# Masked multi-head attention, int8-quantised linear layer and residual on trn2

A Trainium2 kernel in Tile, and a series of changes to it. Each change is traced through the code, then its result is given.

The kernel walks 32 groups (8 batches of 4 blocks of 128 channels) in 512 steps, 16 slots per group, after a lead-in of 9 steps, and interleaves several stages of neighbouring groups in each slot. TensorE computes projections, the products for the row maxima, scores, the value product, denominators, transposes and the linear layer; ScalarE takes the exponentials and copies; VectorE and Pool do reductions, splits, sums and casts. The attention output is normalised, quantised per row, transposed by `turn`, multiplied by the weights in `linear`, and added to `x`. Single-buffered tags such as `"job"`, `"xr"`, `"o"` and `"wq"` pass one slot from tile to tile, so a new tile waits until all accesses to the old one are done. `tc.manual_schedule` names PE, DVE, Activation and Pool, which therefore keep the order of the code, while the loads and stores issued with `nc.sync` are not in that list.

## The reference

~~~python
import numpy as np
import jax
import jax.numpy as jnp
def _softmax(x, axis=-1):
    return jax.nn.softmax(x, axis=axis)
def _gelu(x):
    return jax.nn.gelu(x, approximate=True)
def _silu(x):
    return jax.nn.silu(x)
def _sigmoid(x):
    return jax.nn.sigmoid(x)
def _layernorm(x, axis=-1, eps=1e-05):
    m = jnp.mean(x, axis=axis, keepdims=True)
    v = jnp.var(x, axis=axis, keepdims=True)
    return (x - m) / jnp.sqrt(v + eps)
def _scatter_add(tgt, idx, src, axis=0):
    return tgt.at[idx].add(src)
def _segment_sum(src, seg, n):
    return jax.ops.segment_sum(src, seg, n)
kernel_name = 'mk_adaln_ffn_d1_seqx_r2_d1fd78'
def setup_inputs(seed: int=0):
    np.random.seed(seed)
    _w = jnp.asarray
    def _rec_inputs():
        import jax
        import jax.numpy as jnp
        _rk = jax.random.key(seed)
        x = 7.22e-05 + 1 * jax.random.normal(jax.random.fold_in(_rk, 1), (8, 512, 1024), jnp.float32)
        _lenS = 512 - jax.random.randint(jax.random.fold_in(_rk, 7), (8,), 0, max(1, 512 // 4) + 1, jnp.int32)
        _lenS2 = 512 - jax.random.randint(jax.random.fold_in(_rk, 8), (8,), 0, max(1, 512 // 4) + 1, jnp.int32)
        cond_2048 = jax.random.bernoulli(jax.random.fold_in(_rk, 11), 0.8975, (8, 1024)).astype(jnp.float32)
        return (x, cond_2048)
    x, cond_2048 = _rec_inputs()
    def _L0_cond_setup():
        import jax, jax.numpy as jnp
        import numpy as np
        import math
        D_MODEL = 512
        NUM_HEAD = 16
        NEG_INF = -1e+30
        key = jax.random.key(seed)
        k_x, k_m, k_q, k_k, k_v = jax.random.split(key, 5)
        B, C, T = (4, D_MODEL, 1024)
        x = jax.random.normal(k_x, (B, C, T), dtype=jnp.float32)
        mask = (jax.random.uniform(k_m, (B, T)) < 0.9).astype(jnp.float32)
        limit = math.sqrt(6.0 / (C + C))
        Wq = jax.random.uniform(k_q, (C, C), minval=-limit, maxval=limit, dtype=jnp.float32)
        Wk = jax.random.uniform(k_k, (C, C), minval=-limit, maxval=limit, dtype=jnp.float32)
        Wv = jax.random.uniform(k_v, (C, C), minval=-limit, maxval=limit, dtype=jnp.float32)
        b = jnp.zeros((1,), dtype=jnp.float32)
        return {'x': x, 'mask': mask, 'Wq': Wq, 'Wk': Wk, 'Wv': Wv, 'b': b}
    _L0_cond_all = _L0_cond_setup()
    _L0_cond_in = {k: v for k, v in _L0_cond_all.items() if k in ('Wq', 'Wk', 'Wv', 'b')}
    del _L0_cond_all
    def _L0_ffn_setup():
        import jax, jax.numpy as jnp
        import numpy as np
        EPS = 1e-07
        def per_token_quant_int8(x, eps=EPS):
            absmax = jnp.max(jnp.abs(x), axis=-1, keepdims=True)
            scale = jnp.maximum(absmax, eps) / 127.0
            q = jnp.clip(jnp.round(x / scale), -128, 127).astype(jnp.int8)
            return (q, scale)
        key = jax.random.key(seed)
        k1, k2, k3, k4 = jax.random.split(key, 4)
        B, S, IN, OUT = (4, 2048, 1024, 1024)
        x = jax.random.normal(k1, (B, S, IN), dtype=jnp.float32)
        weight = jax.random.randint(k2, (OUT, IN), -127, 128, dtype=jnp.int32).astype(jnp.int8)
        w_scale = jax.random.uniform(k3, (OUT, 1), dtype=jnp.float32) * 0.01 + 0.0001
        bias = jax.random.normal(k4, (OUT,), dtype=jnp.float32)
        return {'x': x, 'weight': weight, 'w_scale': w_scale, 'bias': bias}
    _L0_ffn_all = _L0_ffn_setup()
    _L0_ffn_in = {k: v for k, v in _L0_ffn_all.items() if k in ('weight', 'w_scale', 'bias')}
    del _L0_ffn_all
    return {'x': x, 'cond_2048': cond_2048, 'L0_cond_Wq': _L0_cond_in['Wq'], 'L0_cond_Wk': _L0_cond_in['Wk'], 'L0_cond_Wv': _L0_cond_in['Wv'], 'L0_cond_b': _L0_cond_in['b'], 'L0_ffn_weight': _L0_ffn_in['weight'], 'L0_ffn_w_scale': _L0_ffn_in['w_scale'], 'L0_ffn_bias': _L0_ffn_in['bias']}
def reference(x, cond_2048, L0_cond_Wq, L0_cond_Wk, L0_cond_Wv, L0_cond_b, L0_ffn_weight, L0_ffn_w_scale, L0_ffn_bias):
    import jax
    import jax.numpy as jnp
    def _L0_cond_ref(x, mask, Wq, Wk, Wv, b):
        import jax, jax.numpy as jnp
        import numpy as np
        import math
        D_MODEL = 512
        NUM_HEAD = 16
        NEG_INF = -1e+30
        B, C, T = x.shape
        H = NUM_HEAD
        Dh = C // H
        def proj(W):
            y = jnp.einsum('oc,bct->bto', W, x)
            return y.reshape(B, T, H, Dh).transpose(0, 2, 1, 3)
        Q, K, V = (proj(Wq), proj(Wk), proj(Wv))
        att = jnp.einsum('bhqd,bhkd->bhqk', Q, K) * (1.0 / math.sqrt(Dh))
        att = att + b[0]
        m = mask[:, None, None, :]
        att = att * m + (1.0 - m) * NEG_INF
        att = jax.nn.softmax(att, axis=-1)
        y = jnp.einsum('bhqk,bhkd->bhqd', att, V)
        y = y.transpose(0, 2, 1, 3).reshape(B, T, C)
        return y.transpose(0, 2, 1)
    def _L0_ffn_ref(x, weight, w_scale, bias):
        import jax, jax.numpy as jnp
        import numpy as np
        EPS = 1e-07
        def per_token_quant_int8(x, eps=EPS):
            absmax = jnp.max(jnp.abs(x), axis=-1, keepdims=True)
            scale = jnp.maximum(absmax, eps) / 127.0
            q = jnp.clip(jnp.round(x / scale), -128, 127).astype(jnp.int8)
            return (q, scale)
        q, in_scale = per_token_quant_int8(x)
        acc = jnp.einsum('bsk,nk->bsn', q, weight, preferred_element_type=jnp.int32)
        out = acc.astype(jnp.float32) * in_scale * w_scale[:, 0] + bias
        return out.astype(jnp.float16)
    x = x + _L0_ffn_ref(_L0_cond_ref(x, cond_2048, L0_cond_Wq, L0_cond_Wk, L0_cond_Wv, L0_cond_b), L0_ffn_weight, L0_ffn_w_scale, L0_ffn_bias)
    return x
_drawn_inputs = setup_inputs
def setup_inputs(seed=0):
    import zlib
    import numpy as np
    out = dict(_drawn_inputs(seed))
    spreads = {}
    factors = {}
    for name, (base, spread) in spreads.items():
        noise = np.random.default_rng([zlib.crc32(name.encode()), seed]).standard_normal(out[name].shape)
        drawn = base * np.exp(spread * noise) if base else spread * noise
        out[name] = jnp.asarray(drawn.astype(out[name].dtype))
    for name, factor in factors.items():
        out[name] = (out[name] * factor).astype(out[name].dtype)
    return out
~~~

## The kernel

This version passes the check below.

~~~python
import math
from contextlib import ExitStack
import concourse.bass as bass
import concourse.tile as tile
from concourse import mybir
from concourse.masks import make_identity
from concourse._compat import with_exitstack
F32 = mybir.dt.float32
F16 = mybir.dt.float16
BF = mybir.dt.bfloat16
I8 = mybir.dt.int8
I32 = mybir.dt.int32
F32R = mybir.dt.float32r
AF = mybir.ActivationFunctionType
ALU = mybir.AluOpType
AX = mybir.AxisListType
PSUM = bass.MemoryType.PSUM
P = 128
DH = 32
HG = P // DH
HALF = 512
NEG = 1e30
HIGH = 3.0e38
ROUND = 12582912.0
EPS = 1e-7
@with_exitstack
def kernel_body(
    ctx: ExitStack,
    tc: tile.TileContext,
    x: bass.AP,
    cond: bass.AP,
    condT: bass.AP,
    wqT: bass.AP,
    wkT: bass.AP,
    wvT: bass.AP,
    att_b: bass.AP,
    w8T: bass.AP,
    w_scale: bass.AP,
    bias: bass.AP,
    out: bass.AP,
):
    nc = tc.nc
    B, C, T = x.shape
    N = out.shape[2]
    NG = C // P
    NT = T // P
    NH = T // HALF
    HN = HALF // P
    n_groups = B * NG
    n_halves = n_groups * NH
    n_steps = n_halves * NT
    SG = NH * NT
    UH = HG * HN
    last = n_groups - 1
    SCALE = 1.0 / math.sqrt(DH)
    const = ctx.enter_context(tc.tile_pool(name="const", bufs=1))
    xpool = ctx.enter_context(tc.tile_pool(name="x", bufs=5))
    mpool = ctx.enter_context(tc.tile_pool(name="mask", bufs=2))
    qkpool = ctx.enter_context(tc.tile_pool(name="qk", bufs=2))
    stack = ctx.enter_context(tc.tile_pool(name="stack", bufs=4))
    epool = ctx.enter_context(tc.tile_pool(name="e", bufs=3))
    small = ctx.enter_context(tc.tile_pool(name="small", bufs=2))
    work = ctx.enter_context(tc.tile_pool(name="work", bufs=1))
    ps_s = ctx.enter_context(tc.tile_pool(name="ps_s", bufs=2, space=PSUM))
    ps_m = ctx.enter_context(tc.tile_pool(name="ps_m", bufs=1, space=PSUM))
    ps_av = ctx.enter_context(tc.tile_pool(name="ps_av", bufs=1, space=PSUM))
    ps_job = ctx.enter_context(tc.tile_pool(name="ps_job", bufs=1, space=PSUM))
    early = [True]
    def bank(name, dtype=F32, shape=(P, HALF)):
        return ps_job.tile(list(shape), dtype, tag="job", name=name)
    x_sb = {}
    def load_x(b, c):
        x_sb[b, c] = xpool.tile([P, T], F32, tag="x", name=f"x_{b}_{c}")
        nc.sync.dma_start(x_sb[b, c], x[b, c * P : (c + 1) * P, :])
    w_qk = {}
    def load_w(i, which):
        cols = slice(i % NG * P, (i % NG + 1) * P)
        name, src = (("wq", wqT), ("wk", wkT))[which]
        w = const.tile([P, NG, P], F32, tag=name, name=f"{name}_{i}")
        nc.sync.dma_start(w, src[:, cols].rearrange("(c p) o -> p c o", p=P))
        w_qk[i, which] = w
    wv_sb = const.tile([P, NG, C], F32, tag="wv", name="wv")
    load_w(0, 1)
    load_x(0, 0)
    load_x(0, 1)
    load_w(0, 0)
    load_x(0, 2)
    load_x(0, 3)
    nb = const.tile([P, 1], F32, tag="nb", name="nb")
    nc.sync.dma_start(nb, att_b[0].partition_broadcast(P))
    cT = const.tile([P, B, NT], F32, tag="cT", name="cT")
    nc.sync.dma_start(cT, condT)
    nc.vector.tensor_scalar(nb, nb, NEG, None, ALU.add)
    ident = const.tile([P, P], BF, tag="ident", name="ident")
    make_identity(nc, ident)
    ones_b = const.tile([P, P], BF, tag="ones_b", name="ones_b")
    nc.gpsimd.memset(ones_b, 1.0)
    ones_f = const.tile([P, DH], F32, tag="ones_f", name="ones_f")
    nc.gpsimd.memset(ones_f, 1.0)
    rounding = const.tile([P, 2], F32, tag="rounding", name="rounding")
    nc.gpsimd.memset(rounding[:, 0:1], ROUND)
    nc.gpsimd.memset(rounding[:, 1:2], -ROUND)
    parts = []
    for a in range(2):
        part = const.tile([P, HN, HG, DH], BF, tag=f"part{a}", name=f"part{a}")
        nc.gpsimd.memset(part, 0.0)
        parts.append(part)
    w8_sb = const.tile([P, NT, N], BF, tag="w8", name="w8_sb")
    ws_sb = const.tile([P, N], F32, tag="ws", name="ws_sb")
    bias_sb = const.tile([P, N], F32, tag="bias", name="bias_sb")
    def load_ffn(k):
        if k == 0:
            nc.sync.dma_start(ws_sb, w_scale[0].partition_broadcast(P))
            nc.sync.dma_start(bias_sb, bias[0].partition_broadcast(P))
        w8 = work.tile([P, N // 4], I32, tag=("o", "o16")[k % 2], name=f"w8raw_{k}")
        nc.sync.dma_start(w8, w8T[k * P : (k + 1) * P, :])
        casts.append(lambda: nc.gpsimd.tensor_copy(w8_sb[:, k, :], w8.bitcast(I8)))
    masks = {}
    def load_mask(b):
        raw = work.tile([P, T], F32, tag="xr", name=f"mask_{b}")
        nc.sync.dma_start(raw, cond[b].partition_broadcast(P))
        masks[b] = raw
    def prepare_mask(b, step):
        if step == 0:
            raw = masks[b]
            top = mpool.tile([P, 1], F32, tag="top", name=f"top_{b}")
            nc.vector.tensor_reduce(top, raw, AX.X, ALU.max)
            less = mpool.tile([P, 1], F32, tag="less", name=f"less_{b}")
            nc.vector.tensor_scalar(less, top, -1.0, None, ALU.mult)
            kbias = mpool.tile([P, NT], F32, tag="kbias", name=f"kbias_{b}")
            row = mpool.tile([P, T], BF, tag="row", name=f"row_{b}")
            masks[b] = row, top, kbias, raw, less
        elif step == 1:
            _, _, kbias, raw, less = masks[b]
            nc.scalar.activation(raw, raw, AF.Identity, bias=less)
            nc.scalar.activation(kbias, cT[:, b, :], AF.Identity, bias=less)
        else:
            row, _, kbias, raw, _ = masks[b]
            nc.scalar.activation(row, raw, AF.Copy, scale=nb)
            nc.scalar.activation(kbias, kbias, AF.Copy, scale=nb)
    full = {}
    splits = {}
    def project(i, which, h, part):
        b, g = divmod(i, NG)
        name = "qk"[which]
        w = w_qk[i, which]
        cols = slice(h * HALF, (h + 1) * HALF)
        if part == 0:
            jobs[name] = bank(f"{name}ps_{i}_{h}")
        acc = jobs[name]
        for c in range(part * NG // 2, (part + 1) * NG // 2):
            nc.tensor.matmul(acc, w[:, c, :], x_sb[b, c][:, cols], start=(c == 0), stop=(c == NG - 1))
        if part == 0:
            return
        if h == 0:
            high = work.tile([P, T], F32R, tag=f"{name}h", name=f"{name}h_{i}")
            low = work.tile([P, T], F32R, tag=f"{name}l", name=f"{name}l_{i}")
            splits[i, which] = high, low
        high, low = splits[i, which]
        f = qkpool.tile([P, HALF], F32, tag=f"{name}{h}", name=f"{name}f_{i}_{h}")
        full[i, which, h] = f
        top = masks[b][1]
        for dst in (high[:, cols], f):
            if which == 0:
                nc.scalar.activation(dst, acc, AF.Copy, scale=top)
            else:
                nc.scalar.copy(dst, acc)
        def rest():
            if which == 0:
                nc.vector.scalar_tensor_tensor(
                    low[:, cols], acc, top, high[:, cols].bitcast(F32), ALU.mult, ALU.subtract
                )
            else:
                nc.vector.tensor_tensor(
                    low[:, cols], acc, high[:, cols].bitcast(F32), ALU.subtract
                )
        later.append(rest)
    def first_projections():
        pair = ps_s.tile([P, NH, HALF], F32, tag="s", name="kps_0")
        accs = [(1, 0, pair[:, 0, :]), (1, 1, pair[:, 1, :]), (0, 0, bank("qps_0"))]
        for c in range(NG):
            for which, h, acc in accs:
                nc.tensor.matmul(
                    acc,
                    w_qk[0, which][:, c, :],
                    x_sb[0, c][:, h * HALF : (h + 1) * HALF],
                    start=(c == 0),
                    stop=(c == NG - 1),
                )
        top = masks[0][1]
        for which in (1, 0):
            name = "qk"[which]
            high = work.tile([P, T], F32R, tag=f"{name}h", name=f"{name}h_0")
            low = work.tile([P, T], F32R, tag=f"{name}l", name=f"{name}l_0")
            splits[0, which] = high, low
        for which, h, acc in accs:
            name = "qk"[which]
            f = qkpool.tile([P, HALF], F32, tag=f"{name}{h}", name=f"{name}f_0_{h}")
            full[0, which, h] = f
            if which == 0:
                nc.scalar.activation(f, acc, AF.Copy, scale=top)
            elif h == 0:
                nc.vector.tensor_copy(f, acc)
            else:
                nc.scalar.copy(f, acc)
        for which, h, acc in accs:
            cols = slice(h * HALF, (h + 1) * HALF)
            high, low = splits[0, which]
            nc.scalar.copy(high[:, cols], full[0, which, h])
            nc.gpsimd.tensor_tensor(
                low[:, cols], full[0, which, h], high[:, cols].bitcast(F32), ALU.subtract
            )
    v_sb = {}
    def project_v(i, h, part):
        b, g = divmod(i, NG)
        HK = NT // 2
        if part == 0:
            jobs["v"] = bank(f"vps_{i}_{h}", shape=(P, HK, P))
        if h == 0 and part == 0:
            v_sb[i] = work.tile([P, NT, P], F32, tag="v", name=f"v_{i}", bufs=2)
        acc = jobs["v"]
        for t in range(part * HK // 2, (part + 1) * HK // 2):
            k = h * HK + t
            for c in range(NG):
                nc.tensor.matmul(
                    acc[:, t, :],
                    x_sb[b, c][:, k * P : (k + 1) * P],
                    wv_sb[:, c, g * P : (g + 1) * P],
                    start=(c == 0),
                    stop=(c == NG - 1),
                )
        if part == 1:
            nc.scalar.copy(v_sb[i][:, h * HK : (h + 1) * HK, :], acc)
    stacks = {}
    def stack_tile(i, j, which):
        stacks[i, j, which] = stack.tile(
            [P, T], F32R, tag="qk"[which], name=f"{'qk'[which]}s_{i}_{j}"
        )
    def stack_head(i, j, which):
        order = ((0, 0, 1, 1), (0, 1, 0, 1))[which]
        high_low = splits[i, which]
        if (i, j, which) not in stacks:
            stack_tile(i, j, which)
        s = stacks[i, j, which]
        for a, part in enumerate(order):
            nc.sync.dma_start(
                s[a * DH : (a + 1) * DH, :].bitcast(F32),
                high_low[part][j * DH : (j + 1) * DH, :].bitcast(F32),
            )
    tops = {}
    def maxima_bank(k):
        pool, tag = (ps_s, "s") if early[0] and k % 3 else (ps_m, "m")
        return pool.tile([P, NH, HALF], F32, tag=tag, name=f"mps_{k}")
    def maxima(k):
        X, u = divmod(k, UH)
        i, h = divmod(X, NH)
        j, n = divmod(u, HN)
        q, kk = stacks[i, j, 0], stacks[i, j, 1]
        if u == 0:
            tops[X] = small.tile([P, HN, HG], F32, tag="tops", name=f"tops_{X}")
        acc = maxima_bank(k)
        n0 = h * HN + n
        for a in range(NH):
            nc.tensor.matmul(
                acc[:, a, :],
                q[:, n0 * P : (n0 + 1) * P],
                kk[:, a * HALF : (a + 1) * HALF],
                start=True,
                stop=True,
            )
        take_maxima(k, acc, X, j, n)
    def first_maxima(k):
        if k == 0:
            tops[0] = small.tile([P, HN, HG], F32, tag="tops", name="tops_0")
        n = k // 2
        accs = [maxima_bank(k + j) for j in range(2)]
        for a in range(NH):
            for j in range(2):
                r = slice(j * DH, (j + 1) * DH)
                nc.tensor.matmul(
                    accs[j][:, a, :],
                    full[0, 0, 0][r, n * P : (n + 1) * P],
                    full[0, 1, a][r, :],
                    start=True,
                    stop=True,
                )
        for j in range(2):
            take_maxima(k + j, accs[j], 0, j, n)
    def take_maxima(k, acc, X, j, n):
        row = masks[X // NH // NG][0]
        rest = work.tile([P, T], BF, tag="rest", name=f"rest_{k}")
        nc.vector.tensor_tensor_reduce(
            out=rest,
            in0=acc.rearrange("p h t -> p (h t)"),
            in1=row,
            scale=-1.0,
            scalar=HIGH,
            op0=ALU.add,
            op1=ALU.min,
            accum_out=tops[X][:, n, j : j + 1],
        )
    shifts = {}
    def split_tops(X):
        left = tops.pop(X)
        part = parts[X % 2]
        for s in range(3):
            piece = part[:, :, :, s]
            nc.gpsimd.tensor_copy(piece, left)
            if s < 2:
                nc.gpsimd.tensor_tensor(left, left, piece, ALU.subtract)
    def place_tops(X):
        tr = bank(f"trps_{X}", BF, (P, HN, P))
        for n in range(HN):
            nc.tensor.transpose(tr[:, n, :], parts[X % 2][:, n].rearrange("p j r -> p (j r)"), ident)
        shifts[X] = small.tile([P, HN, P], BF, tag="shift", name=f"shift_{X}")
        nc.vector.tensor_copy(shifts[X], tr)
    exps = {}
    sums = {}
    def scores(s):
        X, kc = divmod(s, NT)
        i, h = divmod(X, NH)
        kbias = masks[i // NG][2]
        q = full[i, 0, h]
        kh, k0 = divmod(kc, HN)
        k = full[i, 1, kh]
        shift = shifts[X].rearrange("p n t -> p (n t)")
        accs = [ps_s.tile([P, 2, HALF], F32, tag="s", name=f"sps_{s}_{a}") for a in range(2)]
        for j in range(HG):
            r = slice(j * DH, (j + 1) * DH)
            nc.tensor.matmul(
                accs[j // 2][:, j % 2, :], ones_b[r, :], shift[r, :], start=True, stop=False
            )
        for j in range(HG):
            r = slice(j * DH, (j + 1) * DH)
            nc.tensor.matmul(
                accs[j // 2][:, j % 2, :],
                k[r, k0 * P : (k0 + 1) * P],
                q[r, :],
                start=False,
                stop=True,
            )
        e = epool.tile([P, HG, HALF], F32, tag="e", name=f"e_{s}")
        for a, acc in enumerate(accs):
            nc.scalar.activation(
                e[:, 2 * a : 2 * a + 2, :], acc, AF.Exp, bias=kbias[:, kc : kc + 1], scale=SCALE
            )
        exps[s] = e
    def add_up(s):
        X, kc = divmod(s, NT)
        if kc == 0 or X == n_halves - 1:
            return
        if kc == 1:
            sums[X] = work.tile([P, HG, HALF], F32, tag="sum", name=f"sum_{X}", bufs=2)
        other = exps[s - 1] if kc == 1 else sums[X]
        nc.gpsimd.tensor_tensor(sums[X], other, exps[s], ALU.add)
    accs_av = {}
    ys = {}
    def product(s):
        X, kc = divmod(s, NT)
        i, h = divmod(X, NH)
        if kc == 0:
            accs_av[X] = ps_av.tile([P, HALF], F32, tag="av", name=f"av_{X}")
        for j in range(HG):
            r = slice(j * DH, (j + 1) * DH)
            nc.tensor.matmul(
                accs_av[X][r, :],
                v_sb[i][:, kc, r],
                exps[s][:, j, :],
                start=(kc == 0),
                stop=(kc == NT - 1),
            )
        if kc == NT - 1:
            if h == 0:
                ys[i] = work.tile([P, T], F32, tag="y", name=f"y_{i}", bufs=2)
            nc.scalar.copy(ys[i][:, h * HALF : (h + 1) * HALF], accs_av.pop(X))
    dens = {}
    def add_rows(acc, term, start, stop):
        for j in range(HG):
            nc.tensor.matmul(
                acc[j * DH : (j + 1) * DH, :], ones_f, term[:, j, :], start=start, stop=stop
            )
    def take_denominators(X, acc):
        dens[X] = work.tile([P, HALF], F32, tag="den", name=f"den_{X}")
        nc.vector.tensor_copy(dens[X], acc)
    def denominators(X):
        acc = bank(f"dps_{X}")
        add_rows(acc, sums.pop(X), True, True)
        take_denominators(X, acc)
    last_sum = []
    def last_denominators(s):
        kc = s % NT
        if kc == 0:
            last_sum.append(ps_m.tile([P, HALF], F32, tag="m", name="dps_last"))
        add_rows(last_sum[0], exps[s], kc == 0, kc == NT - 1)
        if kc == NT - 1:
            take_denominators(n_halves - 1, last_sum[0])
    def normalise(X, step):
        i, h = divmod(X, NH)
        d = dens[X]
        if step < HN:
            piece = d[:, step * P : (step + 1) * P]
            nc.vector.reciprocal(piece, piece)
        else:
            y = ys[i][:, h * HALF : (h + 1) * HALF]
            nc.vector.tensor_tensor(y, y, d, ALU.mult)
    quants = {}
    def largest(i, h=None):
        y = ys[i] if h is None else ys[i][:, h * HALF : (h + 1) * HALF]
        top = small.tile([P, 1], F32, tag=f"top{h or 0}", name=f"ytop_{i}_{h or 0}")
        nc.vector.tensor_reduce(top, y, AX.X, ALU.max, apply_absolute_value=True)
        return top
    def find_scale(i, top):
        scale = small.tile([P, 1], F32, tag="scale", name=f"scale_{i}")
        nc.vector.tensor_scalar(scale, top, EPS, 1.0 / 127.0, ALU.max, ALU.mult)
        inv = small.tile([P, 1], F32, tag="inv", name=f"inv_{i}")
        nc.vector.reciprocal(inv, scale)
        qt = work.tile([P, T], BF, tag="qt", name=f"qt_{i}")
        quants[i] = inv, scale, qt
    def round_y(i, step, cols=slice(0, T)):
        inv, _, qt = quants[i]
        y = ys[i][:, cols]
        if step == 0:
            nc.scalar.activation(y, y, AF.Identity, bias=rounding[:, 0:1], scale=inv)
        else:
            nc.scalar.activation(qt[:, cols], y, AF.Identity, bias=rounding[:, 1:2])
    def quantise(i, step):
        if step == 0:
            find_scale(i, largest(i))
        else:
            round_y(i, step - 1)
    outs = {}
    def turn(i, pieces=1):
        _, scale, qt = quants.pop(i)
        tr = bank(f"qtps_{i}", BF, (P, NT, P))
        qT = work.tile([P, NT, P], BF, tag="qT", name=f"qT_{i}")
        def rest(ks):
            nc.vector.tensor_scalar(qT[:, ks, :], tr[:, ks, :], -128.0, 127.0, ALU.max, ALU.min)
        for a in range(pieces):
            ks = slice(a * NT // pieces, (a + 1) * NT // pieces)
            for k in range(ks.start, ks.stop):
                nc.tensor.transpose(tr[:, k, :], qt[:, k * P : (k + 1) * P], ident)
            later.append(lambda ks=ks: rest(ks))
        outs[i] = qT, scale
    def linear(i, h):
        b, g = divmod(i, NG)
        if h == 0:
            xr = work.tile([P, T], F32, tag="xr", name=f"xr_{i}")
            nc.sync.dma_start(xr, x[b, g * P : (g + 1) * P, :])
            o = work.tile([P, N], F32, tag="o", name=f"o_{i}")
            o16 = work.tile([P, N], F16, tag="o16", name=f"o16_{i}")
            outs[i] += xr, o, o16
        qT, scale, xr, o, o16 = outs[i]
        cols = slice(h * HALF, (h + 1) * HALF)
        acc = bank(f"fps_{i}_{h}")
        for k in range(NT):
            nc.tensor.matmul(acc, qT[:, k, :], w8_sb[:, k, cols], start=(k == 0), stop=(k == NT - 1))
        def rest():
            nc.vector.scalar_tensor_tensor(
                o[:, cols], acc, scale, ws_sb[:, cols], ALU.mult, ALU.mult
            )
        def finish():
            engine = nc.vector if i == last else nc.gpsimd
            engine.tensor_tensor(o16[:, cols], o[:, cols], bias_sb[:, cols], ALU.add)
            engine.tensor_tensor(o[:, cols], o16[:, cols], xr[:, cols], ALU.add)
            if i == last:
                nc.sync.dma_start(out[b, g * P : (g + 1) * P, cols], o[:, cols])
            elif h == NH - 1:
                nc.sync.dma_start(out[b, g * P : (g + 1) * P, :], o)
        later.append(rest)
        finishes.append(finish)
    ctx.enter_context(
        tc.manual_schedule(
            engines={
                mybir.EngineType.PE,
                mybir.EngineType.DVE,
                mybir.EngineType.Activation,
                mybir.EngineType.Pool,
            }
        )
    )
    jobs = {}
    later = []
    casts = []
    finishes = []
    def flush(items):
        while items:
            items.pop(0)()
    LEAD = 1
    FIRST = -NT - LEAD
    FIRST_ROWS = 4
    def group(i):
        return 0 <= i < n_groups
    def half(X):
        return 0 <= X < n_halves
    def before_units(i, slot):
        if slot == 2 and group(i - 1):
            denominators(2 * i - 1)
        if slot == 10 and group(i):
            denominators(2 * i)
        if slot in (7, 15):
            X = 2 * i + (1 if slot == 7 else 2)
            if half(X):
                place_tops(X)
    def between_units(i, slot):
        if slot in (13, 14) and group(i + 2):
            project(i + 2, 0, 0, slot - 13)
        if slot in (0, 1) and group(i + 1):
            project(i + 1, 0, 1, slot)
        if 2 <= slot < 6 and group(i + 1):
            h, part = divmod(slot - 2, 2)
            project(i + 1, 1, h, part)
        if i < 0:
            if slot in (7, 8):
                project(0, 0, 1, slot - 7)
            if 9 <= slot < 13:
                h, part = divmod(slot - 9, 2)
                project_v(0, h, part)
        elif 8 <= slot < 12 and group(i + 1):
            h, part = divmod(slot - 8, 2)
            project_v(i + 1, h, part)
        slots = (2, 4) if i == last else (6, 12)
        if slot in slots and group(i - 2):
            linear(i - 2, slots.index(slot))
        if i == last:
            if slot == 12:
                turn(i - 1)
            if slot in (13, 14):
                linear(i - 1, slot - 13)
    def after_units(i, slot):
        if 2 <= slot < 6 and group(i - 1):
            normalise(2 * i - 1, slot - 2)
        if slot == 8 and group(i - 1):
            normalise(2 * i - 1, 4)
        if 10 <= slot < 14 and group(i):
            normalise(2 * i, slot - 10)
        if slot == 0 and group(i - 1):
            normalise(2 * i - 2, 4)
        if slot == 14 and i == last:
            normalise(2 * i, 4)
        if 9 <= slot <= 11 and group(i - 1):
            quantise(i - 1, slot - 9)
        if i < 0 and slot in (7, 8):
            which = 8 - slot
            if which == 0:
                load_w(1, 0)
            for j in range(HG):
                stack_tile(0, j, which)
            for j in (2, 3, 0, 1):
                stack_head(0, j, which)
            if which == 0:
                load_w(1, 1)
        if group(i + 1) and i >= 0:
            if slot in (1, 2, 4, 6):
                stack_head(i + 1, (slot + 1) // 2 if slot > 1 else 0, 0)
            if slot in (5, 6):
                stack_head(i + 1, slot - 5, 1)
                if slot == 6:
                    stack_head(i + 1, 2, 1)
                    stack_head(i + 1, 3, 1)
        if group(i + 1):
            b, g = divmod(i + 1, NG)
            if slot in (2, 6) and group(i + 2):
                load_w(i + 2, slot // 6)
            if g == NG - 2 and slot == 13 and b + 1 < B:
                load_mask(b + 1)
            if g == NG - 1 and b + 1 < B:
                if slot < 3:
                    prepare_mask(b + 1, slot)
                if slot == 7:
                    load_x(b + 1, 0)
                if slot == 11:
                    for c in range(1, NG):
                        load_x(b + 1, c)
    load_mask(0)
    nc.sync.dma_start(wv_sb, wvT.rearrange("(c p) o -> p c o", p=P))
    for step in range(3):
        prepare_mask(0, step)
    first_projections()
    for s in range(FIRST, n_steps):
        i, slot = divmod(s, SG)
        if s == 0:
            early[0] = False
        if s >= 0:
            scores(s)
        k = 2 * (s - FIRST)
        units = k < n_halves * UH
        rows = s < FIRST + FIRST_ROWS
        late = s % NT == NT - 1 and s >= -1
        if late and units:
            maxima(k)
        if s >= 1:
            product(s - 1)
            if s > n_steps - NT:
                last_denominators(s - 1)
        if late and half((s + 1) // NT):
            split_tops((s + 1) // NT)
        if slot in (10, 13) or i == last:
            flush(finishes)
        if slot in (2, 4, 10, 12):
            flush(casts)
        if late and s >= 1:
            add_up(s - 1)
        if s >= 0 and s % NT != NT - 2:
            add_up(s)
        before_units(i, slot)
        if rows:
            first_maxima(k)
        elif units and not late:
            maxima(k)
        between_units(i, slot)
        if units and not rows:
            maxima(k + 1)
        if slot == 15 and group(i - 1) and i < last:
            turn(i - 1)
        flush(later)
        after_units(i, slot)
        if i in (0, 1) and slot in (0, 2, 8, 10):
            load_ffn(i * HG + (0, 2, 8, 10).index(slot))
    product(n_steps - 1)
    last_denominators(n_steps - 1)
    tops_y = [largest(last, 0)]
    flush(finishes)
    for step in range(5):
        normalise(2 * last + 1, step)
    tops_y.append(largest(last, 1))
    nc.vector.tensor_tensor(tops_y[0], tops_y[0], tops_y[1], ALU.max)
    find_scale(last, tops_y[0])
    for h in range(NH):
        for step in range(2):
            round_y(last, step, slice(h * HALF, (h + 1) * HALF))
    turn(last, NH)
    flush(later)
    for h in range(NH):
        linear(last, h)
        flush(later)
        flush(finishes)
def kernel(
    x,
    cond_2048,
    L0_cond_Wq,
    L0_cond_Wk,
    L0_cond_Wv,
    L0_cond_b,
    L0_ffn_weight,
    L0_ffn_w_scale,
    L0_ffn_bias,
):
    import numpy as np
    import concourse.bacc as bacc
    from concourse.bass_utils import run_bass_kernel_spmd as run
    x = np.asarray(x)
    cond = np.asarray(cond_2048)
    B, C, T = x.shape
    n_out = np.asarray(L0_ffn_weight).shape[0]
    ins = {
        "x": x,
        "cond": cond,
        "condT": cond.reshape(B, T // P, P).transpose(2, 0, 1),
        "wqT": np.asarray(L0_cond_Wq).T,
        "wkT": np.asarray(L0_cond_Wk).T,
        "wvT": np.asarray(L0_cond_Wv).T,
        "att_b": np.asarray(L0_cond_b).reshape(1, 1),
        "w8T": np.ascontiguousarray(np.asarray(L0_ffn_weight).T).view(np.int32),
        "w_scale": np.asarray(L0_ffn_w_scale).reshape(1, n_out),
        "bias": np.asarray(L0_ffn_bias).reshape(1, n_out),
    }
    nc = bacc.Bacc("TRN2", target_bir_lowering=False, num_devices=1)
    arrays, args = {}, []
    for name, a in ins.items():
        a = np.ascontiguousarray(a)
        arrays[f"in_{name}"] = a
        args.append(
            nc.dram_tensor(
                f"in_{name}", a.shape, mybir.dt.from_np(a.dtype), kind="ExternalInput"
            ).ap()
        )
    args.append(nc.dram_tensor("out_0", (B, C, n_out), F32, kind="ExternalOutput").ap())
    with tile.TileContext(nc) as tc:
        kernel_body(tc, *args)
    r = run(nc, [arrays], core_ids=[0])
    return r.results[0]["out_0"]
~~~

## The check

Each version is built for the chip and then run in the instruction-level simulator with its race detector on. The run must end, and the outputs must be finite and agree with the reference within bounds. A version can fail by a data race (a PSUM bank conflict among them), a semaphore race, a deadlock, NaN or inf, wrong values, a read of memory that it has not written, or a refusal by the build. The simulator fills memory that was never written with NaN and refuses most reads of bytes that still belong to an earlier tile. Tile gives a tile its slot at its first write; tiles of one tag take their slots in the order in which the code first writes them, while other ready work may be reordered; a deadlock over slots is found when the kernel is built.

## Change 1, to the kernel above

~~~diff
--- before.py
+++ after.py
@@ -108,13 +108,13 @@
     w8_sb = const.tile([P, NT, N], BF, tag="w8", name="w8_sb")
     ws_sb = const.tile([P, N], F32, tag="ws", name="ws_sb")
     bias_sb = const.tile([P, N], F32, tag="bias", name="bias_sb")
-    def load_ffn(k):
-        if k == 0:
-            nc.sync.dma_start(ws_sb, w_scale[0].partition_broadcast(P))
-            nc.sync.dma_start(bias_sb, bias[0].partition_broadcast(P))
-        w8 = work.tile([P, N // 4], I32, tag=("o", "o16")[k % 2], name=f"w8raw_{k}")
-        nc.sync.dma_start(w8, w8T[k * P : (k + 1) * P, :])
-        casts.append(lambda: nc.gpsimd.tensor_copy(w8_sb[:, k, :], w8.bitcast(I8)))
+    def load_ffn():
+        nc.sync.dma_start(ws_sb, w_scale[0].partition_broadcast(P))
+        nc.sync.dma_start(bias_sb, bias[0].partition_broadcast(P))
+        for k in range(NT):
+            w8 = work.tile([P, N // 4], I32, tag=("o", "o16")[k % 2], name=f"w8raw_{k}")
+            nc.sync.dma_start(w8, w8T[k * P : (k + 1) * P, :])
+            nc.gpsimd.tensor_copy(w8_sb[:, k, :], w8.bitcast(I8))
     masks = {}
     def load_mask(b):
         raw = work.tile([P, T], F32, tag="xr", name=f"mask_{b}")
@@ -480,7 +480,6 @@
     )
     jobs = {}
     later = []
-    casts = []
     finishes = []
     def flush(items):
         while items:
@@ -539,16 +538,13 @@
             normalise(2 * i, 4)
         if 9 <= slot <= 11 and group(i - 1):
             quantise(i - 1, slot - 9)
-        if i < 0 and slot in (7, 8):
-            which = 8 - slot
-            if which == 0:
-                load_w(1, 0)
+        if i < 0 and slot == 8:
             for j in range(HG):
-                stack_tile(0, j, which)
+                stack_tile(0, j, 0)
+                stack_tile(0, j, 1)
             for j in (2, 3, 0, 1):
-                stack_head(0, j, which)
-            if which == 0:
-                load_w(1, 1)
+                stack_head(0, j, 1)
+                stack_head(0, j, 0)
         if group(i + 1) and i >= 0:
             if slot in (1, 2, 4, 6):
                 stack_head(i + 1, (slot + 1) // 2 if slot > 1 else 0, 0)
@@ -559,8 +555,8 @@
                     stack_head(i + 1, 3, 1)
         if group(i + 1):
             b, g = divmod(i + 1, NG)
-            if slot in (2, 6) and group(i + 2):
-                load_w(i + 2, slot // 6)
+            if group(i + 2) and (slot in (2, 6) if i >= 0 else slot in (9, 10)):
+                load_w(i + 2, slot // 6 if i >= 0 else slot - 9)
             if g == NG - 2 and slot == 13 and b + 1 < B:
                 load_mask(b + 1)
             if g == NG - 1 and b + 1 < B:
@@ -596,8 +592,6 @@
             split_tops((s + 1) // NT)
         if slot in (10, 13) or i == last:
             flush(finishes)
-        if slot in (2, 4, 10, 12):
-            flush(casts)
         if late and s >= 1:
             add_up(s - 1)
         if s >= 0 and s % NT != NT - 2:
@@ -614,8 +608,8 @@
             turn(i - 1)
         flush(later)
         after_units(i, slot)
-        if i in (0, 1) and slot in (0, 2, 8, 10):
-            load_ffn(i * HG + (0, 2, 8, 10).index(slot))
+        if s == FIRST + 3:
+            load_ffn()
     product(n_steps - 1)
     last_denominators(n_steps - 1)
     tops_y = [largest(last, 0)]
~~~

The change gathers the eight `w8raw_{k}` loads and their casts into one `load_ffn()` call at `s == FIRST + 3`, issues group 0's stack copies together at slot 8, and moves group 1's `load_w`. Two things are to be checked: whether each `"o"`/`"o16"` slot is released by its Pool cast before the next load fills it, and whether `splits[0, 0]` and `splits[0, 1]` are complete before `stack_head` copies them.

`FIRST` is -9, so `load_ffn()` runs at `s` = -6, which is `i` = -1, slot 10. Pool `work` has `bufs=1`: `w8raw_0`, 2, 4, 6 share the one `"o"` slot and 1, 3, 5, 7 the one `"o16"` slot. Each tile has one writer, its load, and one reader, the cast traced right behind it. Load k+2 waits for cast k, and cast k waits only for load k and for Pool work traced before it. Pool keeps the casts in code order, so the chain only runs forward. `o_0` is first written by `linear(0, 0)` at `i` = 2, slot 6, after the cast of `w8raw_6`.

`first_projections` writes both halves of `splits[0, 1]` and the first half of `splits[0, 0]`. The second half comes from `project(0, 0, 1, part)` at slots 7 and 8: ScalarE fills `high`, and `flush(later)` traces the `low` subtraction before `after_units`. All 32 stack copies at slot 8 therefore follow every write in code order and wait for it.

`load_w(1, 0)` at slot 9 follows the last read of `wq_0` at slot 8 and precedes `project(1, 0, 0, 0)` at slot 13.

Verdict: it passes the check.

Result: the version passed the check.

## Change 2, on top of change 1

~~~diff
--- before.py
+++ after.py
@@ -247,6 +247,7 @@
                 s[a * DH : (a + 1) * DH, :].bitcast(F32),
                 high_low[part][j * DH : (j + 1) * DH, :].bitcast(F32),
             )
+        stacks[i, j, which] = s
     tops = {}
     def maxima_bank(k):
         pool, tag = (ps_s, "s") if early[0] and k % 3 else (ps_m, "m")
@@ -440,15 +441,14 @@
             for k in range(ks.start, ks.stop):
                 nc.tensor.transpose(tr[:, k, :], qt[:, k * P : (k + 1) * P], ident)
             later.append(lambda ks=ks: rest(ks))
-        outs[i] = qT, scale
+        xr = work.tile([P, T], F32, tag="xr", name=f"xr_{i}")
+        b, g = divmod(i, NG)
+        nc.sync.dma_start(xr, x[b, g * P : (g + 1) * P, :])
+        o = work.tile([P, N], F32, tag="o", name=f"o_{i}")
+        o16 = work.tile([P, N], F16, tag="o16", name=f"o16_{i}")
+        outs[i] = qT, scale, xr, o, o16
     def linear(i, h):
         b, g = divmod(i, NG)
-        if h == 0:
-            xr = work.tile([P, T], F32, tag="xr", name=f"xr_{i}")
-            nc.sync.dma_start(xr, x[b, g * P : (g + 1) * P, :])
-            o = work.tile([P, N], F32, tag="o", name=f"o_{i}")
-            o16 = work.tile([P, N], F16, tag="o16", name=f"o16_{i}")
-            outs[i] += xr, o, o16
         qT, scale, xr, o, o16 = outs[i]
         cols = slice(h * HALF, (h + 1) * HALF)
         acc = bank(f"fps_{i}_{h}")
~~~

The change creates `xr`, `o` and `o16` and issues the `xr` load in `turn` rather than in `linear`, and has `stack_head` store its tile back into `stacks`. Two things are to be checked: whether the `"xr"` slot passes from `mask_{b}` to `xr_{i}` only after every `prepare_mask` step has used it, without a circular wait, and whether `o` and `o16` still take their slots at the writes in `linear`.

`load_mask(b + 1)` runs at `i` = 4b+1, slot 13. For b > 0 the slot's previous tile, `xr_{4b-1}`, is last read by the `finish` of `linear(4b-1, 1)`, which `flush(finishes)` traces earlier in slot 13. `turn(4b)` follows at slot 15, so the `"xr"` tag is first written in the order `xr_{4b-1}`, `mask_{b+1}`, `xr_{4b}`; for b = 0 the first of the three is `mask_0`, last used before the loop.

The mask is read through `prepare_mask` at slots 0, 1 and 2 of `i` = 4b+2, on VectorE and ScalarE, and the load of `xr_{4b}` waits for the last of these. Its only readers are the Pool adds in `finish`, flushed at slots 10 and 13. Nothing that the three mask steps depend on reads `xr_{4b}`, so the wait ends. At `i` = 31, `xr_30` is loaded at slot 12, after the slot 5 flush has read `xr_29`.

`work.tile` for `o` and `o16` binds a name only. `o` is first written by `rest` and `o16` by `finish`, both still queued in `linear`, so their slots pass in the order of the version it starts from. The added `stacks` line stores the same tile under its own key.

Verdict: it passes the check.

Result: the version passed the check.

## Change 3, on top of change 1

~~~diff
--- before.py
+++ after.py
@@ -539,9 +539,6 @@
         if 9 <= slot <= 11 and group(i - 1):
             quantise(i - 1, slot - 9)
         if i < 0 and slot == 8:
-            for j in range(HG):
-                stack_tile(0, j, 0)
-                stack_tile(0, j, 1)
             for j in (2, 3, 0, 1):
                 stack_head(0, j, 1)
                 stack_head(0, j, 0)
@@ -555,8 +552,8 @@
                     stack_head(i + 1, 3, 1)
         if group(i + 1):
             b, g = divmod(i + 1, NG)
-            if group(i + 2) and (slot in (2, 6) if i >= 0 else slot in (9, 10)):
-                load_w(i + 2, slot // 6 if i >= 0 else slot - 9)
+            if group(i + 2) and (slot in (2, 6) if i >= 0 else slot in (7, 8)):
+                load_w(i + 2, slot // 6 if i >= 0 else slot - 7)
             if g == NG - 2 and slot == 13 and b + 1 < B:
                 load_mask(b + 1)
             if g == NG - 1 and b + 1 < B:
~~~

The change drops the up-front `stack_tile` calls, so `stack_head` creates group 0's tiles in the order 2, 3, 0, 1, and issues group 1's `load_w` at slots 7 and 8. Two things are to be checked: whether the `wq_1` load waits for the slot 8 `project` reads of `wq_0` without a circular wait, and whether the `stack` slots are handed to group 1 only after `maxima` finishes with them.

`load_w(1, 0)` is now traced at slot 7 of `i` = -1, while `project(0, 0, 1, 1)` at slot 8 still reads `w_qk[0, 0]`. Tag `"wq"` has one slot, and `wq_0` is released only after all its accessors, the slot 8 matmuls included. The `wq_1` load waits for them. Those matmuls need `wq_0`, the `x` tiles and a bank taken at slot 7, none of which depends on `wq_1`, so the wait ends. `wq_1` is first read at slot 13. `wk_0` is read only in `first_projections`, so `wk_1` at slot 8 meets no later reader.

A stack tile takes its slot at its first copy, and `stack_head` already copied in the order 2, 3, 0, 1; the four `"q"` and four `"k"` slots hold all of group 0. `maxima` last reads its heads 0 to 3 at slots 0, 2, 4 and 6 of `i` = 0. Group 1's `"q"` copies are traced after those reads, at slots 1, 2, 4 and 6, and its `"k"` copies at slots 5 and 6. Group 1 is first read at slot 7, so each handover waits only for accesses traced earlier.

Verdict: it passes the check.

Result: the version passed the check.
